# A change to a kernel

A Trainium2 kernel in raw Bass. Each change is traced through the code before it is run; then its result is given, and at the end why.

## The inputs

The reference program's inputs, by name, type and shape:

~~~text
L0_attn_x: float32 [8, 512, 256]
L0_attn_wq: float32 [64, 256]
L0_attn_wk: float32 [64, 256]
L0_attn_wv: float32 [64, 256]
L0_attn_wo: float32 [256, 64]
L0_ffn_gate_w: float32 [8, 256]
L0_ffn_wg: float32 [8, 256, 352]
L0_ffn_wu: float32 [8, 256, 352]
L0_ffn_wd: float32 [8, 352, 256]
L0_ffn_swg: float32 [256, 704]
L0_ffn_swu: float32 [256, 704]
L0_ffn_swd: float32 [704, 256]
L1_attn_Wq: float32 [256, 256]
L1_attn_bq: float32 [256]
L1_attn_Wk: float32 [256, 256]
L1_attn_bk: float32 [256]
L1_attn_Wv: float32 [256, 256]
L1_attn_bv: float32 [256]
L1_attn_Wp: float32 [256, 256]
L1_attn_bp: float32 [256]
L1_ffn_W1: float32 [8, 256, 1024]
L1_ffn_W2: float32 [8, 1024, 256]
L1_ffn_Wg: float32 [256, 8]
L1_ffn_bg: float32 [8]
~~~

## The kernel

This version passes the check below. Parts that the changes do not touch are left out, as marked.

~~~python
from contextlib import ExitStack
import concourse.bass as bass
from concourse import mybir
F32 = mybir.dt.float32
F32R = mybir.dt.float32r
BF16 = mybir.dt.bfloat16
I32 = mybir.dt.int32
ALU = mybir.AluOpType
ACT = mybir.ActivationFunctionType
AX = mybir.AxisListType
P = 128
B, N, E = 8, 512, 256
TPB = N // P
NT = B * TPB
EC = E // P
D0 = 64
NX = 8
TOP = (2, 1)
# ... lines 19 to 21 left out
NBLK = (NT * TOP[0] + NX - 1, NT * TOP[1] + NX - 1)
# ... lines 23 to 34 left out
NC = len(SC)
HC = HID // P
CH = 4
PACE, LEAD, LAST_STAGE = 3, 10, 10
MIX_STEPS = LEAD + NC * B + 2
# ... lines 40 to 46 stand in the diff
def chunk(step, k):
    n = step - LEAD - k
    return [divmod(n, NC)] if 0 <= n < NC * B else []
def unit(step, first, n):
    u, i = divmod(step - first, 4)
    return [(u, i)] if 0 <= u < NU and i < n else []
def batch(step, first, n=1):
    b, i = divmod(step - first, PRE)
    return [(b, i)] if 0 <= b < B and i < n else []
# ... lines 56 to 66 stand in the diff
    return max(i - 1, 0) * P, min(i + 2, TPB) * P
def norm_numbers():
    number = {}
    for step in range(MIX_STEPS):
        for k, norm in ((7, 1), (0, 0)):
# ... lines 72 to 78 stand in the diff
NORM = norm_numbers()
def build(nc, a, out):
    ctx = ExitStack()
    with ctx:
        def sb(name, shape, dt=F32):
# ... lines 84 to 100 left out
        before = sb("before", [P, P])
        ones = sb("ones", [P, P])
        mask = sb("mask", [P, 3 * P], BF16)
        logits = sb("logits", [P, NT, NX])
        w_gate = sb("w_gate", [P, 2, EC, NX])
        b_gate = sb("b_gate", [P, NX])
# ... lines 107 to 116 left out
        restart = sb("restart", [P, NX, NT])
        descending = sb("descending", [P, NX])
# ... lines 119 to 133 left out
        psum = ctx.enter_context(nc.psum_tensor("psum", [P, 8, 512], F32))
        def carve(t, at, *shape):
# ... lines 136 to 154 left out
        w_qkv = carve(arena, 30720, EC, 3 * E)
        w_p = carve(arena, 30720 + 1536, EC, E)
# ... lines 157 to 164 left out
        xnT = carve(work, 2048, 2, EC, N)
# ... lines 166 to 177 left out
        oT2 = carve(work, 7168, EC, N)
# ... lines 179 to 193 left out
        wa_loaded, bias_loaded, wu0_loaded, wd0_loaded, sh_loaded, wc_loaded = (
            sem(n) for n in ("wa_loaded", "bias_loaded", "wu0_loaded", "wd0_loaded", "sh_loaded", "wc_loaded"))
        w1_loaded = [sem(f"w1_loaded{x}") for x in range(NX)]
# ... lines 197 to 206 left out
        bank_full = [sem(f"bank_full{i}") for i in range(8)]
# ... lines 208 to 225 left out
        done, bank_of, in_bank = {}, {}, {}
        fills = [0] * 8
        def emptied(kind, *k):
# ... lines 229 to 276 left out
            if kind == "qk":
# ... lines 278 to 281 left out
            if kind == "project":
                b, c = k
                return oT2_made, 2 * b + c + 1
            if kind == "residual":
                b, half = k
                return proj_added, 2 * b + half + 1
            if kind == "up1":
                return h_made, k[0] + 1
            if kind == "h1":
                b, half = k
                return aT_made[1], 2 * b + half + 1
# ... lines 293 to 295 left out
        def fill(e, key, bk):
            if bk in in_bank:
                e.wait_ge(*emptied(*in_bank[bk]))
            fills[bk] += 1
            in_bank[bk], bank_of[key], done[key] = key, bk, (bank_full[bk], fills[bk])
        turns = {}
        def next_of(ring):
            n = turns.get(ring, 0)
            turns[ring] = n + 1
            return ring[n % len(ring)]
# ... lines 306 to 309 left out
        S_RING, AGAIN, O_BANK, M_RING = (0, 1, 2), (3, 4), 5, (6, 7)
        def xn_slot(norm, b):
            return NORM[norm, b] % 2
        def norm_number(norm, b):
            return NORM[norm, b] - 2 * B
        def kept_before(norm, b):
            n = NORM[norm, b]
            return sum(k % 2 == n % 2 and k < n for (m, _), k in NORM.items() if m in (1, 3))
# ... lines 318 to 320 left out
        ROUTE_AT, INVERT_AT = (2048, 4096), (0, 0)
        V_NAMES = ("lg", "sc", "eq", "cand", "hot0", "hot1", "tot", "incl")
        def route_tiles(l):
            return {n: carve(work, ROUTE_AT[l] + 256 * i, NT, NX) for i, n in enumerate(V_NAMES)}
        chosen0, chosen1 = route_tiles(0)["eq"], route_tiles(1)["hot0"]
        def pieces(l):
            nblk, at = NBLK[l], INVERT_AT[l]
            hot_r = [carve(work, at + i * CH * P // 2, CH * P // 2).bitcast(BF16)
                     .rearrange("p (t r) -> p t r", t=CH) for i in range(4)]
            at, nb = at + 4 * CH * P // 2, CH * 3 * nblk // 2
# ... lines 331 to 355 stand in the diff
            e.wait_ge(xnT_act, n + 1)
            e.wait_ge(xnT_dve, n + 1)
            if b == 0:
                e.wait_ge(wa_loaded, 16 * 5)
            bk = next_of(A_RING)
            fill(e, ("kv", b), bk)
            for t in range(TPB):
                for c in range(EC):
                    m = e.matmul(psum[:, bk, t * P:(t + 1) * P], xnT[:, xs, c, t * P:(t + 1) * P], w_kv[:, c, :],
                                 start=(c == 0), stop=(c == EC - 1))
            m.then_inc(bank_full[bk], 1)
            bk = next_of(A_RING)
            fill(e, ("q0", b), bk)
            for c in range(EC):
                m = e.matmul(psum[0:D0, bk, :], w_q[:, c, :], xnT[:, xs, c, :], start=(c == 0), stop=(c == EC - 1))
            m.then_inc(bank_full[bk], 1)
        def pe_energy(e, b):
            bk = next_of(A_RING)
            fill(e, ("energy", b), bk)
# ... lines 375 to 378 left out
            m.then_inc(bank_full[bk], 1)
        def pe_fold(e, b):
            bk = next_of(A_RING)
            fill(e, ("fold", b), bk)
            e.wait_ge(en_made, b + 1)
            e.matmul(psum[0:D0, bk, 0:E], en_sb[0:D0, b % 2, :], w_o, start=True, stop=True).then_inc(bank_full[bk], 1)
        def pe_out0(e, b):
            e.wait_ge(ew_made, b + 1)
            e.wait_ge(q_made, b + 1)
            for h in range(TPB // 2):
                bk = next_of(A_RING)
                fill(e, ("out", b, h), bk)
# ... lines 391 to 394 left out
                m.then_inc(bank_full[bk], 1)
        def pe_shared_up(e, b, c):
            w = SC[c]
            pair = next_of(H_RING)
            if c == 0:
                e.wait_ge(xnT_act, NORM[1, b] + 1)
                e.wait_ge(xnT_dve, NORM[1, b] + 1)
                if b == 0:
                    e.wait_ge(sh_loaded, 16 * 4)
            for u in range(2):
                bk = pair[u]
                fill(e, ("up", b, c, u), bk)
# ... lines 407 to 409 left out
                m.then_inc(bank_full[bk], 1)
        def pe_shared_down(e, b, c):
            w, q = SC[c], (b * NC + c) % 3
            if c == 0:
                for bk in (0, 1):
                    fill(e, ("y", b, bk), bk)
            e.wait_ge(aTs_made, b * NC + c + 1)
            for t in range(TPB):
                m = e.matmul(psum[:, t // 2, (t % 2) * E:(t % 2 + 1) * E], aT_s[0:w, q, t * P:(t + 1) * P], sdn[0:w, c, :],
                             start=(c == 0 and t % 2 == 0), stop=(c == NC - 1 and t % 2 == 1), skip_group_check=True)
                if c == NC - 1 and t % 2 == 1:
                    m.then_inc(bank_full[t // 2], 1)
                elif c < NC - 1 and t == TPB - 1:
                    m.then_inc(aTs_read, 1)
        def pe_counts(e, l, ring, chosen):
# ... lines 425 to 429 left out
            e.matmul(psum[:, bk, 256:512], ones[:, :], flat, start=True, stop=True).then_inc(bank_full[bk], 1)
        def pe_piece(e, l, n, ring):
# ... lines 432 to 442 left out
            if n == last:
                m.then_inc(bank_full[bk], 1)
# ... lines 445 to 475 left out
        def pe_turn_rows(e, l, b, xs, bk):
# ... lines 477 to 480 left out
            m.then_inc(bank_full[bk], 1)
        ROWS_BEFORE = [len(range(i, NBLK0, 3)) for i in range(3)]
        def pe_experts0(e):
# ... lines 484 to 487 left out
            for s in range(NBLK0 + 5):
                b = s - 5
                if b >= 0:
# ... lines 491 to 497 left out
                    m.then_inc(bank_full[bk], 1)
                b = s - 4
                if 0 <= b < NBLK0:
# ... lines 501 to 506 left out
                    m.then_inc(bank_full[bk], 1)
                b = s - 3
                if 0 <= b < NBLK0:
# ... lines 510 to 514 left out
                    for u in range(2):
# ... lines 516 to 519 left out
                        m.then_inc(bank_full[pair[u]], 1)
# ... lines 521 to 523 left out
        def pe_scores(e, u, i, half):
            slot = u % SLOTS
            lo_key, hi_key = window(i)
            w = hi_key - lo_key
            if i == 0 and half == 0:
                e.wait_ge(qk_placed[slot], 16 * PLACED * (u // SLOTS + 1))
            for k in range(2):
                hd = 2 * half + k
                if k == 0 or w > 2 * P:
                    bk = next_of(S_RING)
                    fill(e, ("scores", u, i, hd), bk)
                    at = 0
                else:
                    at = w
                    bank_of["scores", u, i, hd] = bk
                    done["scores", u, i, hd] = done["scores", u, i, hd - 1]
                    in_bank[bk] = ("scores", u, i, hd)
                m = e.matmul(psum[:, bk, at:at + w], qT[0:ROWS_S, slot, half, i * P:(i + 1) * P],
                             kz[0:ROWS_S, slot, hd, lo_key:hi_key], start=True, stop=True)
                if k == 1 or w > 2 * P:
                    m.then_inc(bank_full[bk], 1)
        def pe_again(e, u, j, half):
            slot = u % SLOTS
            lo_q, hi_q = window(j)
            w = hi_q - lo_q
            if j == 0 and half == 0:
                e.wait_ge(max_placed, 16 * 2 * (u + 1))
            for k in range(2):
                hd = 2 * half + k
                if w > 2 * P:
                    bk, at = AGAIN[k], 0
                else:
                    bk, at = AGAIN[half], w * k
                if k == 0 or w > 2 * P:
                    fill(e, ("again", u, j, hd), bk)
                else:
                    bank_of["again", u, j, hd], done["again", u, j, hd] = bk, done["again", u, j, hd - 1]
                m = e.matmul(psum[:, bk, at:at + w], kz[0:ROWS_T, slot, hd, j * P:(j + 1) * P],
                             qT[0:ROWS_T, slot, half, lo_q:hi_q], start=True, stop=True)
                if k == 1 or w > 2 * P:
                    m.then_inc(bank_full[bk], 1)
        def pe_maxima(e, u):
            bk = next_of(M_RING)
            fill(e, ("maxima", u), bk)
            e.wait_ge(maxima_made, 2 * (u + 1))
            for t in range(TPB):
                m = e.transpose(psum[0:2 * G, bk, t * P:(t + 1) * P],
                                max_parts[:, t, :, :].rearrange("p h s -> p (h s)").bitcast(F32), ident[:, :])
            m.then_inc(bank_full[bk], 1)
        def pe_values(e, u, j):
            b, g = divmod(u, NG)
            lo, hi = window(j)
            if j == 0:
                fill(e, ("values", u), O_BANK)
            e.wait_ge(v_made, TPB * b + j + 1)
            e.wait_ge(p_masked, u * TPB + j + 1)
            for hh in range(G):
                m = e.matmul(psum[32 * hh:32 * hh + 32, O_BANK, lo:hi], v32[:, b % 2, j, G * g + hh, :],
                             pT[:, j, hh, 0:hi - lo], start=(j == 0), stop=(j == TPB - 1), skip_group_check=True)
            if j < TPB - 1:
                m.then_inc(pT_read, 1)
            else:
                m.then_inc(bank_full[O_BANK], 1)
        def pe_out_rows(e, u):
            bk = next_of(M_RING)
            fill(e, ("o", u), bk)
            e.wait_ge(oT_made, u + 1)
# ... lines 591 to 609 stand in the diff
            fill(e, ("v", b, t), bk)
            for k in range(EC):
                m = e.matmul(psum[:, bk, 0:E], xnT[:, xs, k, t * P:(t + 1) * P], w_qkv[:, k, 2 * E:3 * E],
                             start=(k == 0), stop=(k == EC - 1))
            m.then_inc(bank_full[bk], 1)
        def pe_project(e, b, c):
            bk = next_of(M_RING)
            fill(e, ("project", b, c), bk)
            e.wait_ge(o_made, NG * (b + 1))
# ... lines 619 to 665 stand in the diff
                pe_piece(e, 1, n, M_RING)
        def pe_experts1(e):
            e.wait_ge(route_step, EXPERT_AT[1])
            for s in range(NBLK1 + 5):
                b = s - 5
                if b >= 0:
                    fill(e, ("down1", b), 7)
                    e.wait_ge(aT_made[1], 2 * (b + 1))
                    x = e.value_load(blk_expert[0:1, 1, b:b + 1], min_val=0, max_val=NX - 1)
# ... lines 675 to 677 left out
                    m.then_inc(bank_full[7], 1)
                b = s - 4
                if 0 <= b < NBLK1:
                    e.wait_ge(h_made, b + 1)
                    for half in range(2):
                        bk = 4 + half
                        fill(e, ("h1", b, half), bk)
                        for c in range(HC // 2):
                            at = (half * HC // 2 + c) * P
                            m = e.transpose(psum[:, bk, c * P:(c + 1) * P], h1[:, b % 2, at:at + P], ident[:, :])
                        m.then_inc(bank_full[bk], 1)
                b = s - 3
                if 0 <= b < NBLK1:
                    pair = ((0, 1), (2, 3))[b % 2]
                    e.wait_ge(xsT_made[1], b + 1)
                    if b < NX:
                        e.wait_ge(w1_loaded[b], 16 * 2)
                    for u in range(2):
                        fill(e, ("up1", b, u), pair[u])
                    x = e.value_load(blk_expert[0:1, 1, b:b + 1], min_val=0, max_val=NX - 1)
                    for u in range(2):
# ... lines 699 to 702 left out
                        m.then_inc(bank_full[pair[u]], 1)
# ... lines 704 to 707 left out
        def _(e):
# ... lines 709 to 713 left out
        def act_turned(e, norm, b, dst):
            e.wait_ge(*done["turn", norm, b, 0])
            e.activation(dst, psum[:, bank_of["turn", norm, b, 0], :], ACT.Copy).then_inc(xnT_act, 1)
        def xnT_free(e, norm, b):
            before_it = [k for k, n in NORM.items() if n == NORM[norm, b] - 2]
            if norm == 0 and b >= 2:
                e.wait_ge(*done["q0", b - 2])
            if norm in (2, 3) and before_it[0][0] == 2:
                e.wait_ge(*done["v", before_it[0][1], TPB - 1])
                e.wait_ge(*done["qk", before_it[0][1], EC - 1, 1])
            if norm in (2, 3) and before_it[0][0] == 3:
                e.wait_ge(*done["gate", 1, before_it[0][1]])
        def act_mix(e):
# ... lines 727 to 731 left out
            for dst, n, w in ((b_v, "bv", E), (b_p, "bp", E), (b_gate, "bg", NX)):
                e.dma_start(dst[:, :], a[n].rearrange("(o n) -> o n", o=1).broadcast_to([P, w])).then_inc(bias_loaded, 16)
            e.dma_start(b_qk[:, :, :].rearrange("p i c -> p (i c)"), a["bqkT"]).then_inc(bias_loaded, 16)
            for s in range(MIX_STEPS):
                for b in due(s, 9):
                    act_turned(e, 1, b, xnT_all[:, b, 0, :])
                for b in due(s, 5):
# ... lines 739 to 741 left out
                    e.activation(ew_sb[0:D0, b % 2, :], psum[0:D0, bank_of["fold", b], 0:E], ACT.Copy,
                                 scale=scale).then_inc(ew_made, 1)
                for b in due(s, 4):
# ... lines 745 to 747 left out
                    e.activation(en_sb[0:D0, b % 2, :], psum[0:D0, bank_of["energy", b], 0:D0],
                                 ACT.Copy).then_inc(en_made, 1)
                for b in due(s, 3):
# ... lines 751 to 753 left out
                    e.activation(kv_sb[:, b % 2, :, :], psum[:, bank_of["kv", b], :], ACT.Copy).then_inc(kv_made, 1)
                for b in due(s, 2):
                    xnT_free(e, 0, b)
                    act_turned(e, 0, b, xnT[:, b % 2, 0, :])
                for b, c in chunk(s, 0):
# ... lines 759 to 762 left out
                    e.activation(sil[0:SC[c], n % 2, :], psum[0:SC[c], bank_of["up", b, c, 0], :],
# ... lines 764 to 768 left out
        def act_turned_rows(e, l, b, xsT):
# ... lines 770 to 772 left out
            e.activation(xsT[:, b % 2, :], psum[:, bank_of["rows", l, b], 0:E], ACT.Copy).then_inc(xsT_made[l], 1)
        def act_experts0(e):
            e.wait_ge(s_added, B)
            for s in range(NBLK0 + 5):
                b = s - 3
                if 0 <= b < NBLK0:
# ... lines 779 to 781 left out
                    e.activation(hsil[:, b % 2, :], psum[:, bank_of["up0", b, 0], 0:INTER],
                                 ACT.Silu).then_inc(sil0_made, 1)
                b = s - 2
                if 0 <= b < NBLK0:
                    act_turned_rows(e, 0, b, xsT0)
        def act_attention(e):
            e.wait_ge(*done["down0", NBLK0 - 1])
# ... lines 789 to 805 stand in the diff
                            e.wait_ge(*done["o", u - 1])
                        e.wait_ge(*done["values", u])
# ... lines 808 to 816 stand in the diff
            n, s = NORM[norm, b], xn_slot(norm, b)
            if tiles[0] == 0:
                e.wait_ge(shift_made, norm_number(norm, b) + 1)
                last = [k for k, m in NORM.items() if m == n - 2][0]
                e.wait_ge(*done["turn", *last, EC - 1])
                e.wait_ge(normed_kept[s], 16 * kept_before(norm, b))
            for t in tiles:
                i = b * TPB + t
                m = e.activation(xn[:, s, t, :], X[:, i, :], ACT.Identity, bias=shift[:, i:i + 1], scale=rstd[:, i:i + 1])
            if tiles[-1] == TPB - 1:
                m.then_inc(xn_made, 1)
        def act_exp(e, u, j, half):
            w = window(j)[1] - window(j)[0]
            if half == 0 and u == 0 and j == 0:
                e.wait_ge(moe_added, 2 * TPB)
            if half == 0 and u > 0:
# ... lines 833 to 836 left out
            bk = bank_of["again", u, j, 2 * half]
            for i in range(2):
                e.wait_ge(*done["again", u, j, 2 * half + i])
            if w > 2 * P:
                src = psum[:, bk:bk + 2, 0:w]
            else:
                src = psum[:, bk, :].rearrange("p (h n) -> p h n", h=2)
            e.activation(pT[:, j, 2 * half:2 * half + 2, 0:w], src, ACT.Exp, scale=1.0 / E ** 0.5).then_inc(p_exped, 1)
        def act_maxima(e, u):
# ... lines 846 to 848 left out
            e.activation(max_T[0:2 * G, :], psum[0:2 * G, bank_of["maxima", u], :], ACT.Copy).then_inc(max_T_made, 1)
        def act_projected(e, b, c):
            if c == 0 and b > 0:
                e.wait_ge(*done["residual", b - 1, 1])
            e.wait_ge(*done["project", b, c])
            e.activation(oT2[:, c, :], psum[:, bank_of["project", b, c], :], ACT.Copy).then_inc(oT2_made, 1)
        def act_high(e, b, c, i):
            if EC * b + c > 0:
                e.wait_ge(strips_kept[i], 16 * KEPT * (EC * b + c))
            if qk_number(b, c, i) == 0:
                e.wait_ge(bias_loaded, 16 * 4)
            e.wait_ge(*done["qk", b, c, i])
            e.activation(hi[:, i, :], psum[:, bank_of["qk", b, c, i], :], ACT.Identity,
                         bias=b_qk[:, i, c:c + 1]).then_inc(hi_made, 1)
        def act_experts1(e):
            for s in range(NBLK1 + 5):
                b = s - 3
                if 0 <= b < NBLK1:
# ... lines 867 to 869 left out
                    first = bank_of["up1", b, 0]
                    e.activation(h1[:, b % 2, :], psum[:, first:first + 2, :].rearrange("p a n -> p (a n)"),
# ... lines 872 to 876 left out
        def _(e):
# ... lines 878 to 912 left out
        def dve_turned(e, norm, b, dst):
            e.wait_ge(*done["turn", norm, b, 1])
            e.tensor_copy(dst, psum[:, bank_of["turn", norm, b, 1], :]).then_inc(xnT_dve, 1)
        def dve_gate(e, l, b):
            e.wait_ge(*done["gate", l, b])
# ... lines 918 to 920 left out
        def dve_consts(e):
# ... lines 922 to 929 left out
            e.tensor_scalar(descending[:, :], blk_no[:, 0:NX], -1.0, float(NX), ALU.mult, ALU.add).then_inc(consts_made, 1)
        def dve_mix(e):
            dve_consts(e)
            finder = dve_find(e, 0)
            for s in range(MIX_STEPS):
# ... lines 935 to 960 left out
                for b in due(s, 3):
# ... lines 962 to 964 left out
                    e.tensor_copy(qT_sb[0:D0, b % 4, :], psum[0:D0, bank_of["q0", b], :]).then_inc(q_made, 1)
# ... lines 966 to 993 left out
        def dve_route(e, l):
            top, nblk, at = TOP[l], NBLK[l], ROUTE_AT[l]
# ... lines 996 to 1066 left out
            n_x, upto, first = small[:, 8, 0:NX], small[:, 9, 0:NX], small[:, 10, 0:NX]
# ... lines 1068 to 1106 left out
        def dve_invert(e, l):
# ... lines 1108 to 1113 left out
            for j in range(top):
# ... lines 1115 to 1123 left out
                for q in range(NT // CH):
# ... lines 1125 to 1127 left out
                    spread = lambda v, w: v.rearrange("p (t o) -> p t o", o=1).broadcast_to([P, CH, w])
# ... lines 1129 to 1131 left out
                    e.tensor_tensor(hot_r[s], repeat(count[:, :]), spread(part[:, 2, ts], P), ALU.is_equal)
                    e.tensor_tensor(hot_b[s][:, :, 2, :], repeat(blk_no[:, 0:nblk]), spread(part[:, 3, ts], nblk),
                                    ALU.is_equal).then_inc(hot_made, 1)
                    e.wait_ge(hot_made, PIECES_BEFORE[l] + n + 1)
                    e.tensor_tensor(hot_b[s][:, :, 0, :], hot_b[s][:, :, 2, :], spread(count[:, ts], nblk), ALU.mult)
# ... lines 1137 to 1139 left out
            for _ in range(2):
                yield
            bk = bank_of["invert", l]
# ... lines 1143 to 1162 left out
        def dve_experts0(e):
            for s in range(NBLK0 + 5):
                b = s - 5
                if b >= 0:
# ... lines 1167 to 1169 left out
                    e.tensor_copy(y0[:, b % 3, :], psum[:, bank_of["down0", b], 0:E]).then_inc(y_made[0], 1)
                b = s - 4
                if 0 <= b < NBLK0:
                    bk = bank_of["h0", b]
# ... lines 1174 to 1179 left out
                if 0 <= b < NBLK0:
                    e.wait_ge(sil0_made, b + 1)
                    e.wait_ge(*done["up0", b, 1])
                    e.tensor_tensor(hsil[:, b % 2, :], hsil[:, b % 2, :], psum[:, bank_of["up0", b, 1], 0:INTER],
                                    ALU.mult).then_inc(hsil_made, 1)
        def dve_attention(e):
            e.wait_ge(*done["down0", NBLK0 - 1])
            for s in range(FIRST_STEP, LAST_STEP):
                for u, i in unit(s, 4, 1):
                    dve_maxima(e, u)
# ... lines 1190 to 1225 stand in the diff
            if t < TPB:
                return first_got[:, 2 * t + j, :], gathered[2 * t + j], 16
            k = 2 * (t - TPB) + j
            return c_got[:, k % 4, :], gathered[k % 4], 16 * (k // 4 + 2)
        def dve_add_fetched(e, t, j):
            src, got, n = got_slot(t, j)
# ... lines 1232 to 1236 left out
            e.scalar_tensor_tensor(X[:, t, :], src, top_w[:, j, t:t + 1], X[:, t, :], ALU.mult,
                                   ALU.add).then_inc(moe_added, 1)
        def dve_v(e, b, t):
# ... lines 1240 to 1246 left out
            e.tensor_tensor(v32[:, b % 2, t, :, 0:DH], heads(psum[:, bank_of["v", b, t], 0:E]), heads(b_v[:, :]),
                            ALU.add).then_inc(v_made, 1)
        def dve_low(e, b, c, i):
            e.wait_ge(hi_made, qk_number(b, c, i) + 1)
            e.scalar_tensor_tensor(lo[:, i, :], psum[:, bank_of["qk", b, c, i], :], b_qk[:, i, c:c + 1],
                                   hi[:, i, :].bitcast(F32), ALU.add, ALU.subtract).then_inc(lo_made, 1)
        def dve_mask(e, u, i, hd):
            b, g = divmod(u, NG)
            lo_key, hi_key = window(i)
            w, off, n = hi_key - lo_key, i * P - lo_key, (u * TPB + i) * G + hd
            at = w * (hd % 2) if w <= 2 * P else 0
# ... lines 1258 to 1260 left out
            e.tensor_tensor_reduce(
                masked[:, n % 2, 0:w], psum[:, bank_of["scores", u, i, hd], at:at + w], mask[:, P - off:P - off + w], 1.0,
                MASKED, ALU.add, ALU.max, mx[:, b % 2, i, G * g + hd:G * g + hd + 1]).then_inc(mx_made, 1)
        def dve_maxima(e, u):
            b, g = divmod(u, NG)
# ... lines 1266 to 1273 left out
        def dve_out_rows(e, u):
            b, g = divmod(u, NG)
            v = psum[:, bank_of["o", u], :].rearrange("p (t h f) -> p t h f", t=TPB, h=G)
# ... lines 1277 to 1286 left out
        def dve_residual(e, b, half):
            t0 = b * TPB + 2 * half
            e.wait_ge(bias_added, b + 1)
            e.wait_ge(*done["residual", b, half])
            e.tensor_tensor(X[:, t0:t0 + 2, :].rearrange("p t c -> p (t c)"), X[:, t0:t0 + 2, :].rearrange("p t c -> p (t c)"),
                            psum[:, bank_of["residual", b, half], :], ALU.add).then_inc(proj_added, 1)
        def dve_experts1(e):
            for s in range(NBLK1 + 5):
# ... lines 1295 to 1302 left out
                if 0 <= b < NBLK1:
                    if b >= 2:
                        e.wait_ge(*done["down1", b - 2])
                    for half in range(2):
                        e.wait_ge(*done["h1", b, half])
                        e.tensor_copy(hT1[:, b % 2, half * N:(half + 1) * N],
                                      psum[:, bank_of["h1", b, half], :]).then_inc(aT_made[1], 1)
        @block.vector
        def _(e):
# ... lines 1312 to 1314 left out
            for _ in dve_find(e, 1):
                pass
            dve_experts1(e)
        def pool_consts(e):
# ... lines 1319 to 1321 left out
            e.affine_select(out=ident[:, :], in_=ident[:, :], compare_op=ALU.not_equal, fill=1.0, base=0,
# ... lines 1323 to 1327 left out
            e.affine_select(out=before[:, :], in_=before[:, :], compare_op=ALU.is_gt, fill=0.0, base=0,
                            pattern=[[1, P]], channel_multiplier=-1)
            e.affine_select(out=mask[:, 0:P], in_=mask[:, 0:P], compare_op=ALU.is_ge, fill=MASKED, base=0,
                            pattern=[[1, P]], channel_multiplier=-1)
            e.affine_select(out=mask[:, 2 * P:], in_=mask[:, 2 * P:], compare_op=ALU.is_ge, fill=MASKED, base=0,
# ... lines 1333 to 1335 left out
        def pool_scale(e, norm, b):
            s = slice(b * TPB, (b + 1) * TPB)
            e.wait_ge(veps_made, NORM[norm, b] + 1)
            e.tensor_tensor(rstd[:, s], veps[:, s], minus_half[:, s], ALU.pow).then_inc(rstd_made, 1)
            if norm >= 2:
                e.wait_ge(less_made, norm_number(norm, b) + 1)
                e.wait_ge(rstd_made, NORM[norm, b] + 1)
                e.tensor_tensor(shift[:, s], less[:, s], rstd[:, s], ALU.mult).then_inc(shift_made, 1)
        def pool_rows(e, l, b, xs):
            if b >= 3:
                e.wait_ge(*done["rows", l, b - 3])
            e.indirect_dma_start(out=xs[:, b % 3, :], out_offset=None, in_=normed[l],
                                 in_offset=bass.IndirectOffsetOnAxis(ap=token_of[:, l, b:b + 1], axis=0)
                                 ).then_inc(rows_got[b % 3], 16)
        def pool_experts0(e):
# ... lines 1351 to 1353 left out
            for i in range(2):
                e.wait_ge(normed_kept[i], 16 * sum(n % 2 == i for (m, _), n in NORM.items() if m == 1))
# ... lines 1356 to 1358 left out
                    pool_key_pads(e, b // 4 - 1, b)
        def pool_fetch(e, t, j):
            dst, got, _ = got_slot(t, j)
            if t == 0 and j == 0:
                for i in range(3):
# ... lines 1364 to 1370 stand in the diff
                                 ).then_inc(got, 16)
        def pool_key_pads(e, i, b):
            if i == 0:
                for bk in (0, 1):
                    e.wait_ge(*done["y", B - 1, bk])
                e.wait_ge(*done["gate", 0, B - 1])
# ... lines 1377 to 1381 left out
            e.affine_select(out=ones_at[:, 0::2, :], in_=ones_at[:, 0::2, :].bitcast(F32), compare_op=ALU.is_ge, fill=0.0, base=1,
                            pattern=[[0, G // 2], [0, N]], channel_multiplier=-1)
            e.affine_select(out=ones_at[:, 1::2, :], in_=ones_at[:, 1::2, :].bitcast(F32), compare_op=ALU.is_ge, fill=0.0, base=-2,
                            pattern=[[0, G // 2], [0, N]], channel_multiplier=1).then_inc(key_pads_made, 1)
            e.wait_ge(key_pads_made, i + 1)
        def pool_value_pads(e):
            e.memset(v32[:, :, :, :, DH + 1:], 0.0)
# ... lines 1389 to 1395 stand in the diff
                        e.wait_ge(bias_loaded, 16 * 4)
                    e.tensor_tensor(X[:, t0:t0 + TPB, :], X[:, t0:t0 + TPB, :],
                                    b_p[:, :].rearrange("p (o c) -> p o c", o=1).broadcast_to([P, TPB, E]),
                                    ALU.add).then_inc(bias_added, 1)
                for u, j in unit(s, 7, 4):
                    w = window(j)[1] - window(j)[0]
                    e.wait_ge(p_exped, (u * TPB + j + 1) * 2)
                    if j > 0:
                        m = e.affine_select(out=pT[:, j, :, 0:P], in_=pT[:, j, :, 0:P], compare_op=ALU.is_ge, fill=0.0,
                                            base=0, pattern=[[0, G], [1, P]], channel_multiplier=-1)
                    if j < TPB - 1:
# ... lines 1407 to 1417 stand in the diff
            e.wait_ge(tokens_made, 2)
            e.wait_ge(resid_kept, 16 * B)
            for i in range(2):
                e.wait_ge(normed_kept[i], 16 * sum(n % 2 == i for (m, _), n in NORM.items() if m in (1, 3)))
            for s in range(NBLK1 + 5):
# ... lines 1423 to 1439 left out
        def _(e):
            pool_consts(e)
            for (norm, b), n in NORM.items():
# ... lines 1443 to 1447 left out
        def sp_normed(e, l, b):
            norm = (1, 3)[l]
            s = xn_slot(norm, b)
            e.wait_ge(xn_made, NORM[norm, b] + 1)
            e.dma_start(normed[l].rearrange("(b t p) c -> p b t c", p=P, t=TPB)[:, b, :, :],
                        xn[:, s, :, :]).then_inc(normed_kept[s], 16)
        def sp_keep(e, b, c, i):
# ... lines 1455 to 1460 left out
            for part, src in enumerate(((hi, hi, lo), (hi, lo, hi))[i]):
                e.dma_start(strips[m % 2, i, :, part, :, :], src[:, i, :].bitcast(F32)).then_inc(strips_kept[i], 16)
        def sp_place(e, u):
            slot, m, h0 = u % SLOTS, u // 2, G * (u % 2)
            if u == 0:
                e.wait_ge(key_pads_made, SLOTS)
            if u >= SLOTS:
                e.wait_ge(*done["again", u - SLOTS, TPB - 1, G - 1])
            for i in range(2):
                e.wait_ge(strips_kept[i], 16 * KEPT * (m + 1))
            keys, queries = (strips[m % 2, i, h0:h0 + G] for i in range(2))
            for k in range(2):
                e.dma_start(kz[ROWS_H * k:ROWS_H * (k + 1), slot, k::2, :].bitcast(F32),
                            keys[k::2].rearrange("q s d n -> (s d) q n")).then_inc(qk_placed[slot], 16)
            e.dma_start(qT[0:ROWS_S, slot, :, :].bitcast(F32),
                        queries.rearrange("(q k) s d n -> (k s d) q n", k=2)
                        ).then_inc(qk_placed[slot], 16)
        def sp_place_maxima(e, u):
            e.wait_ge(max_T_made, u + 1)
            for half in range(G // 2):
                e.dma_start(qT[ROWS_S:ROWS_T, u % SLOTS, half, :].bitcast(F32), max_T[4 * half:4 * half + 4, :].bitcast(F32)).then_inc(max_placed, 16)
        def sp_expert(e, x):
            if x == 0:
                e.wait_ge(*done["again", NU - 1, TPB - 1, G - 1])
            if x == 1:
                e.wait_ge(*done["values", NU - 1])
            if x == NX - 1:
                e.wait_ge(*done["residual", B - 1, 1])
            e.dma_start(w1[:, x, :, :], a["w1"][x].rearrange("(c p) n -> p c n", p=P)).then_inc(w1_loaded[x], 16)
            e.dma_start(w2[:, x, :, :], a["w2"][x].rearrange("(c p) n -> p c n", p=P)).then_inc(w1_loaded[x], 16)
        def sp_mix(e):
# ... lines 1492 to 1508 left out
            e.dma_start(w_qkv, a["wqkvT"].rearrange("(c p) n -> p c n", p=P)).then_inc(wc_loaded, 16)
            e.dma_start(w_p, a["wpT"].rearrange("(c p) n -> p c n", p=P)).then_inc(wc_loaded, 16)
        @block.sync
        def _(e):
            sp_mix(e)
            for b in range(NBLK0):
# ... lines 1515 to 1533 stand in the diff
            for i in range(3):
                e.wait_ge(out_kept[i], 16 * len(range(i, NBLK1, 3)))
def kernel(**inputs):
    import numpy as np
# ... lines 1538 to 1560 left out
~~~

## The check

Each version is built for the chip and then run in the instruction-level simulator with its race detector on. The run must end, and the outputs must be finite and agree with the reference within bounds. A version can fail by a data race, a semaphore race, a deadlock, NaN or inf, wrong values, a read of memory that it has not written, or a refusal by the build. The simulator fills memory that was never written with NaN and refuses most reads of bytes that still belong to an earlier tile.

## Change 1, to the kernel above

~~~diff
--- before.py
+++ after.py
@@ -40,7 +40,8 @@
 ROUTED_AT = PACE * (B - 1) + LAST_STAGE + 1
 NU = B * NG
 PRE = 4 * NG
-FIRST_STEP, LAST_STEP = -PRE - 6, 4 * NU + 24
+FIRST_STEP, LAST_STEP = -PRE - 10, 4 * NU + 33
+TURN_AT, GATE_AT = (-11, 43), (45, 47)
 def due(step, k):
     b, rest = divmod(step - k, PACE)
     return [b] if rest == 0 and 0 <= b < B else []
@@ -56,11 +57,11 @@
 def spread(step, at):
     return [(b, n) for n, first in enumerate(at) for b, _ in batch(step, first)]
 def qk_due(step):
-    return spread(step, (-7, -5, 1, 3))
+    return spread(step, (-9, -7, -1, 1))
 def v_due(step):
-    return spread(step, (-6, -2, 2, 6))
+    return spread(step, (-8, -2, 0, 4))
 def residual_due(step):
-    return spread(step, (29, 31))
+    return spread(step, (29, 35))
 def values_due(step):
     return [(u, 0) for u, _ in unit(step, 10, 1)] + [(u, 1) for u, _ in unit(step, 12, 1)]
 def window(i):
@@ -72,7 +73,7 @@
             for b in due(step, k):
                 number[norm, b] = len(number)
     for step in range(FIRST_STEP, LAST_STEP):
-        for first, norm in ((32, 3), (-12, 2)):
+        for first, norm in ((36, 3), (-15, 2)):
             for b, _ in batch(step, first):
                 number[norm, b] = len(number)
     return number
@@ -331,25 +332,27 @@
             hot_b = [carve(work, at + i * nb, nb).bitcast(BF16)
                      .rearrange("p (t k b) -> p t k b", t=CH, k=3) for i in range(4)]
             return hot_r, hot_b
-        def pe_turn_batch(e, norm, b, ring):
+        def pe_turn_batch(e, norm, b, ring, halves=range(EC)):
             s = xn_slot(norm, b)
             e.wait_ge(xn_made, NORM[norm, b] + 1)
-            for c in range(EC):
+            for c in halves:
                 bk = next_of(ring)
                 fill(e, ("turn", norm, b, c), bk)
                 for t in range(TPB):
                     m = e.transpose(psum[:, bk, t * P:(t + 1) * P], xn[:, s, t, c * P:(c + 1) * P], ident[:, :])
                 m.then_inc(bank_full[bk], 1)
-        def pe_gate(e, l, b, src, norm, ring):
-            e.wait_ge(xnT_act, NORM[norm, b] + 1)
-            e.wait_ge(xnT_dve, NORM[norm, b] + 1)
-            bk = next_of(ring)
-            fill(e, ("gate", l, b), bk)
-            for t in range(TPB):
+        def pe_gate(e, l, b, src, norm, ring, tiles=range(TPB)):
+            if tiles[0] == 0:
+                e.wait_ge(xnT_act, NORM[norm, b] + 1)
+                e.wait_ge(xnT_dve, NORM[norm, b] + 1)
+                fill(e, ("gate", l, b), next_of(ring))
+            bk = bank_of["gate", l, b]
+            for t in tiles:
                 for c in range(EC):
                     m = e.matmul(psum[:, bk, t * NX:(t + 1) * NX], src[:, c, t * P:(t + 1) * P], w_gate[:, l, c, :],
                                  start=(c == 0), stop=(c == EC - 1))
-            m.then_inc(bank_full[bk], 1)
+            if tiles[-1] == TPB - 1:
+                m.then_inc(bank_full[bk], 1)
         def pe_qkv0(e, b):
             n = NORM[0, b]
             xs = b % 2
@@ -591,19 +594,20 @@
             for t in range(TPB):
                 m = e.transpose(psum[:, bk, t * P:(t + 1) * P], oT[:, t * P:(t + 1) * P], ident[:, :])
             m.then_inc(bank_full[bk], 1)
-        def pe_qk(e, b, c, i):
+        def pe_qk(e, b, c, i, k):
             xs = NORM[2, b] % 2
-            if c == 0 and i == 0:
-                e.wait_ge(xnT_act, NORM[2, b] + 1)
-                e.wait_ge(xnT_dve, NORM[2, b] + 1)
-                if b == 0:
-                    e.wait_ge(wc_loaded, 16 * 2)
-            bk = next_of(M_RING)
-            fill(e, ("qk", b, c, i), bk)
+            if k == 0:
+                if c == 0 and i == 0:
+                    e.wait_ge(xnT_act, NORM[2, b] + 1)
+                    e.wait_ge(xnT_dve, NORM[2, b] + 1)
+                    if b == 0:
+                        e.wait_ge(wc_loaded, 16 * 2)
+                fill(e, ("qk", b, c, i), next_of(M_RING))
+            bk = bank_of["qk", b, c, i]
             n0 = (1 - i) * E + c * P
-            for k in range(EC):
-                m = e.matmul(psum[:, bk, :], w_qkv[:, k, n0:n0 + P], xnT[:, xs, k, :], start=(k == 0), stop=(k == EC - 1))
-            m.then_inc(bank_full[bk], 1)
+            m = e.matmul(psum[:, bk, :], w_qkv[:, k, n0:n0 + P], xnT[:, xs, k, :], start=(k == 0), stop=(k == EC - 1))
+            if k == EC - 1:
+                m.then_inc(bank_full[bk], 1)
         def pe_v(e, b, t):
             xs = NORM[2, b] % 2
             bk = next_of(M_RING)
@@ -619,47 +623,47 @@
             for t in range(TPB):
                 m = e.transpose(psum[:, bk, t * P:(t + 1) * P], o[:, t, c * P:(c + 1) * P], ident[:, :])
             m.then_inc(bank_full[bk], 1)
-        def pe_residual(e, b, half):
-            bk = next_of(M_RING)
-            fill(e, ("residual", b, half), bk)
-            e.wait_ge(oT2_made, 2 * (b + 1))
-            for t in (2 * half, 2 * half + 1):
-                for c in range(EC):
-                    m = e.matmul(psum[:, bk, (t % 2) * E:(t % 2 + 1) * E], oT2[:, c, t * P:(t + 1) * P], w_p[:, c, :],
-                                 start=(c == 0), stop=(c == EC - 1))
-            m.then_inc(bank_full[bk], 1)
+        def pe_residual(e, b, half, t):
+            if t == 0:
+                fill(e, ("residual", b, half), next_of(M_RING))
+                e.wait_ge(oT2_made, 2 * (b + 1))
+            bk = bank_of["residual", b, half]
+            at = (2 * half + t) * P
+            for c in range(EC):
+                m = e.matmul(psum[:, bk, t * E:(t + 1) * E], oT2[:, c, at:at + P], w_p[:, c, :],
+                             start=(c == 0), stop=(c == EC - 1))
+            if t == 1:
+                m.then_inc(bank_full[bk], 1)
         def pe_attention(e):
             for s in range(FIRST_STEP, LAST_STEP):
-                for u, i in unit(s, 0, 4):
-                    pe_scores(e, u, i, 0)
-                for u, j in unit(s, 7, 4):
-                    pe_again(e, u, j, 0)
-                for u, _ in unit(s, 14, 1):
-                    pe_out_rows(e, u)
-                for b, t in qk_due(s):
-                    pe_qk(e, b, *divmod(t, 2))
-                for b, t in v_due(s):
-                    pe_v(e, b, t)
-                for b, _ in batch(s, -9):
-                    pe_turn_batch(e, 2, b, M_RING)
-                for b, _ in batch(s, 28):
-                    pe_project(e, b, 0)
-                    pe_project(e, b, 1)
-                for b, half in residual_due(s):
-                    pe_residual(e, b, half)
-                for b, _ in batch(s, 36):
-                    pe_turn_batch(e, 3, b, M_RING)
-                for b, _ in batch(s, 37):
-                    pe_gate(e, 1, b, xnT[:, NORM[3, b] % 2, :, :], 3, M_RING)
-                for u, i in values_due(s):
-                    pe_values(e, u, 2 * i)
-                    pe_values(e, u, 2 * i + 1)
-                for u, i in unit(s, 0, 4):
-                    pe_scores(e, u, i, 1)
-                for u, j in unit(s, 7, 4):
-                    pe_again(e, u, j, 1)
-                for u, _ in unit(s, 4, 1):
-                    pe_maxima(e, u)
+                for half in range(2):
+                    for u, i in unit(s, 0, 4):
+                        pe_scores(e, u, i, half)
+                    for u, j in unit(s, 7, 4):
+                        pe_again(e, u, j, half)
+                    for b, t in qk_due(s):
+                        pe_qk(e, b, *divmod(t, 2), half)
+                    for norm, first in ((2, TURN_AT[0]), (3, TURN_AT[1])):
+                        for b, _ in batch(s, first):
+                            pe_turn_batch(e, norm, b, M_RING, (half,))
+                    for b, h in residual_due(s):
+                        pe_residual(e, b, h, half)
+                    for b, i in spread(s, GATE_AT):
+                        pe_gate(e, 1, b, xnT[:, NORM[3, b] % 2, :, :], 3, M_RING, (2 * i + half,))
+                    if half == 0:
+                        for u, i in values_due(s):
+                            pe_values(e, u, 2 * i)
+                            pe_values(e, u, 2 * i + 1)
+                    else:
+                        for u, _ in unit(s, 4, 1):
+                            pe_maxima(e, u)
+                        for u, _ in unit(s, 14, 1):
+                            pe_out_rows(e, u)
+                        for b, t in v_due(s):
+                            pe_v(e, b, t)
+                        for b, _ in batch(s, 28):
+                            pe_project(e, b, 0)
+                            pe_project(e, b, 1)
         def pe_route1(e):
             pe_counts(e, 1, M_RING, chosen1)
             for n in range(TOP[1] * NT // CH):
@@ -789,17 +793,10 @@
             for s in range(FIRST_STEP, LAST_STEP):
                 for u, j in unit(s, 7, 4):
                     act_exp(e, u, j, 0)
-                for b, t in qk_due(s):
-                    act_high(e, b, *divmod(t, 2))
-                for b, _ in batch(s, -9):
-                    xnT_free(e, 2, b)
-                    act_turned(e, 2, b, xnT[:, NORM[2, b] % 2, 0, :])
-                for b, _ in batch(s, 28):
-                    act_projected(e, b, 0)
-                    act_projected(e, b, 1)
-                for b, _ in batch(s, 36):
-                    xnT_free(e, 3, b)
-                    act_turned(e, 3, b, xnT[:, NORM[3, b] % 2, 0, :])
+                for norm, first in ((2, TURN_AT[0]), (3, TURN_AT[1])):
+                    for b, _ in batch(s, first):
+                        xnT_free(e, norm, b)
+                        act_turned(e, norm, b, xnT[:, NORM[norm, b] % 2, 0, :])
                 for u, i in values_due(s):
                     if i == 1:
                         if u > 0:
@@ -808,9 +805,14 @@
                         e.activation(oT, psum[:, O_BANK, :], ACT.Copy).then_inc(oT_made, 1)
                 for u, j in unit(s, 7, 4):
                     act_exp(e, u, j, 1)
+                for b, t in qk_due(s):
+                    act_high(e, b, *divmod(t, 2))
                 for u, _ in unit(s, 4, 1):
                     act_maxima(e, u)
-                for first, norm in ((-11, 2), (33, 3)):
+                for b, _ in batch(s, 28):
+                    act_projected(e, b, 0)
+                    act_projected(e, b, 1)
+                for first, norm in ((-14, 2), (37, 3)):
                     for b, i in batch(s, first, 2):
                         act_norm(e, norm, b, (2 * i, 2 * i + 1))
         def act_norm(e, norm, b, tiles):
@@ -1190,36 +1192,36 @@
                 for u, i in unit(s, 0, 4):
                     dve_mask(e, u, i, 0)
                     dve_mask(e, u, i, 1)
-                for u, _ in unit(s, 14, 1):
+                for b, t in qk_due(s - 1):
+                    dve_low(e, b, *divmod(t, 2))
+                for u, _ in unit(s, 15, 1):
                     dve_out_rows(e, u)
-                for b, t in v_due(s):
+                for b, t in v_due(s - 1):
                     dve_v(e, b, t)
-                for b, _ in batch(s, -9):
+                for b, _ in batch(s, TURN_AT[0] + 1):
                     xnT_free(e, 2, b)
                     dve_turned(e, 2, b, xnT[:, NORM[2, b] % 2, 1, :])
-                for b, half in residual_due(s):
+                for b, half in residual_due(s - 1):
                     dve_residual(e, b, half)
-                for b, _ in batch(s, 36):
+                for b, _ in batch(s, TURN_AT[1] + 1):
                     xnT_free(e, 3, b)
                     dve_turned(e, 3, b, xnT[:, NORM[3, b] % 2, 1, :])
-                for b, _ in batch(s, 37):
+                for b, _ in batch(s, GATE_AT[1] + 1):
                     dve_gate(e, 1, b)
                 for u, i in unit(s, 0, 4):
                     dve_mask(e, u, i, 2)
                     dve_mask(e, u, i, 3)
-                for b, t in qk_due(s):
-                    dve_low(e, b, *divmod(t, 2))
-                for b, i in batch(s, -PRE - 3, 2 * TPB):
+                for b, i in batch(s, -PRE - 7, 2 * TPB):
                     t, j = b * TPB + i // 2, i % 2
                     dve_add_fetched(e, t, j)
                     if j == 1:
                         e.wait_ge(moe_added, 2 * t + 2)
                         dve_stats(e, t)
-                for b, i in residual_due(s):
+                for b, i in residual_due(s - 1):
                     e.wait_ge(proj_added, 2 * b + i + 1)
                     for t in (2 * i, 2 * i + 1):
                         dve_stats(e, b * TPB + t)
-                for first, norm in ((-12, 2), (32, 3)):
+                for first, norm in ((-15, 2), (36, 3)):
                     for b, _ in batch(s, first):
                         dve_scale(e, norm, b)
         def got_slot(t, j):
@@ -1364,7 +1366,7 @@
                     e.wait_ge(result_kept[i], 16 * len(range(i, NBLK0, 3)))
                 e.wait_ge(*done["down0", NBLK0 - 1])
             n = 2 * t + j
-            if t >= TPB and n - 2 * TPB >= 4:
+            if t >= TPB:
                 e.wait_ge(moe_added, n - 3)
             e.indirect_dma_start(out=dst, out_offset=None, in_=results,
                                  in_offset=bass.IndirectOffsetOnAxis(ap=slot_of[:, j, t:t + 1], axis=0)
@@ -1389,7 +1391,7 @@
             e.memset(v32[:, :, :, :, DH:DH + 1], 1.0).then_inc(pads_made, 1)
         def pool_attention(e):
             for s in range(FIRST_STEP, LAST_STEP):
-                for b, _ in batch(s, -9):
+                for b, _ in batch(s, -12):
                     t0 = b * TPB
                     e.wait_ge(xn_made, NORM[2, b] + 1)
                     if b == 0:
@@ -1407,11 +1409,11 @@
                         m = e.affine_select(out=pT[:, j, :, w - P:w], in_=pT[:, j, :, w - P:w], compare_op=ALU.is_ge,
                                             fill=0.0, base=0, pattern=[[0, G], [-1, P]], channel_multiplier=1)
                     m.then_inc(p_masked, 1)
-                for b, i in batch(s, -PRE - 6, 2 * TPB):
+                for b, i in batch(s, -PRE - 10, 2 * TPB):
                     pool_fetch(e, b * TPB + i // 2, i % 2)
-                if s == -11:
+                if s == -13:
                     pool_value_pads(e)
-                for first, norm in ((-12, 2), (32, 3)):
+                for first, norm in ((-15, 2), (36, 3)):
                     for b, _ in batch(s, first):
                         pool_scale(e, norm, b)
         def pool_experts1(e):
@@ -1515,19 +1517,19 @@
                 e.wait_ge(y_made[0], b + 1)
                 e.dma_start(results[b * P:(b + 1) * P, :], y0[:, b % 3, :]).then_inc(result_kept[b % 3], 16)
             for s in range(FIRST_STEP, LAST_STEP):
-                for u, _ in unit(s, -3, 1):
-                    sp_place(e, u)
+                for u, _ in unit(s, 5, 1):
+                    sp_place_maxima(e, u)
                 for b, t in qk_due(s - 1):
                     sp_keep(e, b, *divmod(t, 2))
-                for u, _ in unit(s, 4, 1):
-                    sp_place_maxima(e, u)
-                for b, _ in batch(s, 31):
+                for u, _ in unit(s, -4, 1):
+                    sp_place(e, u)
+                for b, _ in batch(s, 38):
                     e.wait_ge(proj_added, 2 * (b + 1))
                     e.dma_start(resid.rearrange("(b t p) c -> p b t c", p=P, t=TPB)[:, b, :, :],
                                 X[:, b * TPB:(b + 1) * TPB, :]).then_inc(resid_kept, 16)
-                for b, _ in batch(s, 34):
+                for b, _ in batch(s, 41):
                     sp_normed(e, 1, b)
-                for step, xs in ((7, (0,)), (9, tuple(range(1, NX - 1))), (20, (NX - 1,))):
+                for step, xs in ((7, (0,)), (9, tuple(range(1, NX - 1))), (22, (NX - 1,))):
                     if s == 4 * NU + step:
                         for x in xs:
                             sp_expert(e, x)
~~~

### Trace

1. Hunks in order.
- FIRST_STEP, LAST_STEP, TURN_AT and GATE_AT: step ranges, plus the places of the turns and gates.
- qk_due, v_due, residual_due: new offsets for fills of M_RING (PSUM banks 6 and 7).
- norm_numbers: offsets 36 and -15; alters NORM and the slots of xn and xnT.
- pe_turn_batch: takes `halves`. pe_gate: takes `tiles`, fills at tile 0, increments bank_full at tile 3.
- pe_qk: split by k. pe_residual: split by t.
- pe_attention: one loop over `half`.
- ACT: act_high, act_projected and act_norm move.
- DVE: dve_low, dve_v, dve_residual, dve_turned, dve_gate and dve_out_rows run a step later; fetched adds at -PRE-7.
- pool_fetch: `if t >= TPB:` adds waits on moe_added. pool_attention: offsets move.
- SP: order and offsets of placing, keeping, resid and normed stores.

2. Constants. sp_place uses `m, h0 = u // 2, G * (u % 2)` and waits for KEPT*(m+1), while act_high counts chunks as EC*b+c with EC=2. So there are four units per batch: NG=4, PRE=16, NU=32. FIRST_STEP=-26 and LAST_STEP=161. The first fetch, at -PRE-10=-26, fits. The last gate read by DVE, at 48+112=160, is inside the range.

3. pool_fetch. For t=4, j=0, n=8: the wait is moe_added >= 5; for n=11 it is >= 8. Fetches of batch 0 run at steps -26..-19, its adds on DVE at -23..-16, and fetches of batch 1 at -10..-3. Batch 0 fetches (t<4) carry no such wait, so its eight adds do not depend on batch 1 fetches. The wait can be met; it is stricter than before.

4. NORM and slots. Norm 2 starts at -15, 1, 17, 33, 49; norm 3 at 36, 52. From number 16: (2,0) 16, (2,1) 17, (2,2) 18, (2,3) 19, (3,0) 20, (2,4) 21, (3,1) 22. Norm (3,0) takes xnT slot 0 after (2,2). The last v of batch 2 is at 4+32=36 and the turn is at 43; xnT_free waits for `done["v", ..., TPB - 1]` and `done["qk", ..., EC - 1, 1]`. (2,4) turns at 53 after v(3,3) at 52. xn slot 0 is rewritten at 37, after the turn of (2,2) at 21, and act_norm waits for that turn and normed_kept. The slots hold.

5. The split of pe_qk. k=0 opens a bank in half 0, k=1 closes it in half 1. Does another M_RING fill take that bank in between? qk steps mod 16 are 7, 9, 15, 1. In half 0 of those steps the turns (5, 11), residual (13, 3) and gate opening (13) do not fall. Maxima, out rows, v and project come later, in the second half, after qk. No bank is retaken; start at k=0 clears bits and k=1 adds with no other matmul into that bank between. This closes.

6. The split of pe_residual. At mod 13 half 0 fills residual then gate: two different banks of the ring. Half 1 writes t=1 of the residual before any further fill. At mod 3 no other fill falls before it. The residual closes within its step. Its second start clears written bits of the bank, but the t=0 group is finished by then, so its data stays.

7. The split of pe_gate is longer: `GATE_AT = (45, 47)`. For b=0: step 45 half 0 gives tiles (0,), half 1 (1,); step 47 gives (2,) and (3,). The fill happens at 45, and `if tiles[-1] == TPB - 1:` puts the only bank_full increment at step 47, half 1. The bank stays open across all of step 46. Which M_RING fills lie in that interval?

8. Fills by hand, ring `(6, 7)`, simple alternation by next_of.
- Step 45, half 0: residual_due gives 45-29=16, so b=1, h=0: fill of bank X. Then gate(1,0): fill of the other bank Y.
- Step 45, half 1: residual t=1 and gate tile 1, no fills. Unit offsets 4 and 14 give remainders 1 and 3; v_due and project do not fall.
- Step 46, half 0: no qk (mod 14), turn, residual or gate.
- Step 46, half 1: unit(46,14,1): 32/4, so u=8, remainder 0: pe_out_rows(8) fills X. v_due: 46+2=48, so b=3, t=1: pe_v(3,1) fills Y.

So v(3,1) takes the very bank that gate(1,0) still has open.

9. What does that fill do? `if bk in in_bank: e.wait_ge(*emptied(*in_bank[bk]))`, with in_bank[Y] = ("gate", 1, 0). The gate branch of emptied is in lines left out, and so is the body of dve_gate after its wait. What the printed lines show is that the reader is dve_gate, which begins `e.wait_ge(*done["gate", l, b])`, that is bank_full[Y] at the count for this fill. That count is supplied only by tile 3's matmul in step 47. That matmul stands behind pe_v(3,1)'s wait in the PE stream. PE waits for DVE to empty the gate, DVE waits at step 48 for the gate's last increment, and that increment stands behind PE's wait.

10. Could another increment meet it? bank_full[Y] rises only by PE matmuls placed in Y, and between those two there are none. Could the pattern be avoided for b=0 by missing v work? No: v(3,1) exists since B=8, and out_rows u=8 exists since NU=32. The old code filled and completed the gate in one call at step 37, so no fill stood inside it.

11. Could a fault come before step 46? Late reads by DVE: qk at mod 7 in Y, maxima X and v Y at mod 8. The v fill waits for dve_low, which DVE does in step 8 after masks 0 and 1, whose scores PE issued in half 0 of the same step. It progresses. Projects at 28: maxima, project 0, project 1, then residual at 29 waits for oT2_made, made by ACT at 28. It progresses.

12. ACT's act_high comes after act_exp half 1, while PE's half 1 issues again before qk k=1: same order. DVE dve_low still waits for hi_made before its read of the same bank, so the two readers stay apart. The pool's bias add at -12 waits for xn_made, after the act_norm steps -14 and -13. sp_place at -4 comes after sp_keep for qk(0,0,1) at -7+1=-6 and waits for strips_kept in any case. No earlier fault is seen.

13. Weighing. The gate bank held from step 45 to 47 in a two-bank ring, with two fills in step 46, is a cycle on every schedule; the waits are all in program order of PE. The hidden branch of emptied would have to name something other than the gate's reader to avoid it, which is unlikely. The forecast is a deadlock, with PE stuck at the fill for v(3,1) and the others stopping behind it.

Verdict before the run: it deadlocks (chance of passing: 4 in 100).

### Result

The version deadlocked.

~~~text
DeadlockException: Deadlock detected!
simulate(): machine quiescent with 25 timeline(s) still parked — deadlock:
  core 0 I-16838: parked on SemWait { wait: SyncWait { sync_type: semaphore, id: 160, ant_name: Some("bank_full3"), wait_mode: sem_ge_imm, wait_value: Some(120), wait_reg: None }, receive_overhead_ns: 4 }
  core 0 I-20486: parked on SemWait { wait: SyncWait { sync_type: semaphore, id: 158, ant_name: Some("bank_full1"), wait_mode: sem_ge_imm, wait_value: Some(92), wait_reg: None }, receive_overhead_ns: 7 }
  core 0 I-23215: parked on SemWait { wait: SyncWait { sync_type: semaphore, id: 207, ant_name: Some("p_exped"), wait_mode: sem_ge_imm, wait_value: Some(82), wait_reg: None }, receive_overhead_ns: 35 }
  core 0 I-24448: parked on SemWait { wait: SyncWait { sync_type: semaphore, id: 202, ant_name: Some("hi_made"), wait_mode: sem_ge_imm, wait_value: Some(15), wait_reg: None }, receive_overhead_ns: 0 }
[cut]
~~~

## Trying a fix

Steps 8 and 9 found it: PE stands at v(3,1) in step 46. Pool's p_exped 82 is u=10, j=0, step 47; hi_made 15 is likely step 47's qk. PE's line is cut away. The gate must close before step 46; one step in two halves supplies that without DVE edits.

~~~diff
--- before.py
+++ after.py
@@ -42,5 +42,5 @@
 PRE = 4 * NG
 FIRST_STEP, LAST_STEP = -PRE - 10, 4 * NU + 33
-TURN_AT, GATE_AT = (-11, 43), (45, 47)
+TURN_AT, GATE_AT = (-11, 43), (45, 45)
 def due(step, k):
     b, rest = divmod(step - k, PACE)
~~~

At 45 half 0 issues tiles 0 and 2, half 1 tiles 1 and 3 with the increment, and no M_RING fill falls between. DVE reads at 46 after masks 0 and 1, whose scores precede v(3,1) on PE, so that fill can proceed. Every other fill's second predecessor in the ring is read in time. The new tile order keeps groups whole. The risk is a hidden race or wait after step 46, in left-out lines. Chance of passing: 80 in 100.

The patched version passed the check.

The run confirms that closing the gate in step 45 removes the cycle, and that no later fault was hidden for the check; the patched version was not run on a chip. This cures the fault. It gives up the spread over two steps and keeps the split in halves. "The gate must close before step 46" is too strong: closing in step 46 ahead of v(3,1) would do if `dve_gate` also read in step 46.

## Why change 1 failed

The rule is in `fill`: `e.wait_ge(*emptied(*in_bank[bk]))` waits for the bank's last occupant to be read, so an occupant's increment must precede that wait in PE's own order. The earlier kernel completed each gate inside one `pe_gate` call, so no fill could stand between.

A chip would hang too (not run). The waits are the program's own, and the Trainium skill's page "Debugging Trainium Hangs" lists unsatisfiable semaphore waits as a cause.

The trace in hindsight. Steps 7 to 9 decided it; their ring order and step remainders hold, and so do the NORM numbers of step 4.

Step 9 is false in "DVE waits at step 48 for the gate's last increment". DVE never reaches step 48. It stops first in step 47 at `dve_mask`, whose scores stand behind PE's blocked fill. The cycle remains.

Steps 9 and 13 rested on the left-out gate branch of `emptied`. Both runs fit that reading. The wait for `p_exped` 82 belongs to step 47, so the run passed the earlier places that step 11 weighs. The patched version keeps the NORM offsets and LAST_STEP and passes, which bears out the later slots of step 4. It reads the last gate at 158, so the 160 of step 2 rests on the count alone.

To carry over. When a PSUM fill is split over several calls in a hand-ordered engine queue, list every fill of the same bank ring between the opening and the final increment. If one reaches the open bank, its wait for the reader blocks the increment that the reader needs.
